# A change to a kernel

A Trainium2 kernel in Tile for eight cores. Each change is traced through the code before it is run; then its result is given, and at the end why.

## The inputs

From the reference program:

~~~python
kernel_name = 'mk_prb_d1_jaxref_r4_6e888b'
~~~

The reference program's inputs, by name, type and shape, before any split over the cores:

~~~text
L0_attn_x: bfloat16 [8, 1024, 256]
L0_attn_Wq: bfloat16 [256, 256]
L0_attn_bq: bfloat16 [256]
L0_attn_Wk: bfloat16 [256, 256]
L0_attn_bk: bfloat16 [256]
L0_attn_Wv: bfloat16 [256, 256]
L0_attn_bv: bfloat16 [256]
L0_attn_Wo: bfloat16 [256, 256]
L0_attn_bo: bfloat16 [256]
L0_ffn_Wg: bfloat16 [256, 8]
L0_ffn_W1: bfloat16 [8, 256, 352]
L0_ffn_W2: bfloat16 [8, 256, 352]
L0_ffn_W3: bfloat16 [8, 352, 256]
L0_ffn_Ws1: bfloat16 [256, 704]
L0_ffn_Ws2: bfloat16 [256, 704]
L0_ffn_Ws3: bfloat16 [704, 256]
~~~

## The kernel

This version passes the check below.

~~~python
import numpy as np
import ml_dtypes
import concourse.bass as bass
import concourse.tile as tile
from concourse import mybir
from concourse.libnrt import PhysicalAddress, get_dma_mask_from_physical, logical_to_physical_core_id
F32 = mybir.dt.float32
BF16 = mybir.dt.bfloat16
I32 = mybir.dt.int32
U32 = mybir.dt.uint32
U16 = mybir.dt.uint16
AF = mybir.ActivationFunctionType
OP = mybir.AluOpType
AX = mybir.AxisListType
EN = mybir.EngineType
NB = 8
WIN = 2
NK = WIN * 128
SHIFT = 60.0
KEYUP = 30.0
CAP = 336
NT = 3
ROWS = 128 * NT
SLOTS = 8 * ROWS
CHUNKS = ((6, 8), (4, 6), (2, 4), (0, 1), (1, 2))
NOSYNC = mybir.DependencyInfo(mybir.DependencyClass.NoSync, mybir.DependencyReason.DATA)
def input_shard_spec():
    return {"L0_attn_x": (("core_a", "core_b", "hbm"), None, None)}
def _consts(nc):
    bf = ml_dtypes.bfloat16
    c = {}
    c["ident"] = np.eye(128, dtype=np.float32)
    c["utri"] = np.triu(np.ones((128, 128), np.float32), 1)
    c["i8"] = np.broadcast_to(np.arange(8), (128, NB, 8))
    c["it24"] = np.broadcast_to(np.arange(8 * NT), (128, 8 * NT))
    c["it128"] = np.broadcast_to(np.arange(128), (128, 128))
    c["blk"] = np.broadcast_to(np.tile(np.arange(NB), 2), (128, 2 * NB))
    p = np.arange(128)
    c["cols"] = np.stack([p, 0.25 * (p // 16 % 2 == 0), 0.25 * (p // 16 % 2 == 1)], 1)
    slope = 2.0 ** (-np.arange(16) / 16.0)
    rel = (1024 - NK + p[:, None] + 128 * np.arange(WIN)[None, :]) - 1023.0
    c["ebias"] = np.exp(rel[:, :, None] * slope + KEYUP).astype(np.float32).astype(bf)
    c["hsel"] = p[:, None] // 16 == np.arange(8)[None, :]
    c["lastb"] = np.broadcast_to((slope.reshape(2, 8, 1) * np.arange(-7, 1)).astype(bf).astype(np.float32), (128, 2, 8, 8))
    cols, at = {}, 0
    parts = []
    for k, v in c.items():
        v2 = np.asarray(v, np.float32).reshape(128, -1)
        cols[k] = (at, v2.shape[1])
        at += v2.shape[1]
        parts.append(v2)
    tab = np.concatenate(parts, 1)
    tab = np.pad(tab, ((0, 0), (0, -tab.shape[1] % 16))).astype(bf)
    rel_d = nc.inline_tensor(np.concatenate([np.arange(1024) - 1023.0, slope]).astype(np.float32).reshape(1, 1040), name="c_rel")
    return nc.inline_tensor(tab, name="c_tab"), tab.shape[1], cols, rel_d
def kernel(tc, ins, outs):
    nc = tc.nc
    w = {k.split("_")[-1]: v for k, v in ins.items()}
    with (
        tc.sbuf_pool(name="big", bufs=1) as big,
        tc.sbuf_pool(name="work", bufs=3) as work,
    ):
        osb = big.tile([128, NB, 256], BF16, name="osb")
        with tc.manual_schedule():
            with tc.psum_pool(name="psa", bufs=1) as ps:
                S = _front(tc, nc, w, big, work, ps, _consts(nc))
            with tc.psum_pool(name="psb", bufs=1, reuse_waits="tile") as ps:
                _experts(tc, nc, big, work, ps, S)
            with tc.psum_pool(name="psc", bufs=1, reuse_waits="tile") as ps:
                _tail(tc, nc, big, work, ps, osb, S)
        with tc.sbuf_pool(name="rv", bufs=1) as rv:
            _gather(tc, nc, outs[0], rv, osb)
class _State:
    pass
class _Guard:
    def __init__(self, nc, big, work, S, hsel, lastb, ident, ones, ov):
        self.nc, self.big, self.work, self.S = nc, big, work, S
        self.hsel, self.lastb, self.ident, self.ones, self.ov = hsel, lastb, ident, ones, ov
    def last_keys(self):
        V, S = self.nc.vector, self.S
        self.kl = self.big.tile([128, 2, 8, 8], BF16, name="kl")
        self.kt = self.big.tile([128, 2, 8], BF16, name="klt")
        for o in range(2):
            V.tensor_tensor(out=self.kt[:, o], in0=S.kT[:, 2 * o, NK - 8:], in1=S.kT[:, 2 * o + 1, NK - 8:], op=OP.add)
        for o in range(2):
            V.tensor_tensor(out=self.kl[:, o], in0=self.hsel.unsqueeze(2).to_broadcast([128, 8, 8]), in1=self.kt[:, o].unsqueeze(1).to_broadcast([128, 8, 8]), op=OP.mult)
        self.lb = self.big.tile([128, NB, 2, 8], F32, name="lb")
    def lower(self, o, alloc):
        V, T, S = self.nc.vector, self.nc.tensor, self.S
        p = alloc((128, 512), F32, "plb")
        pv = p.rearrange("p (b x) -> p b x", b=NB)
        for b in range(NB):
            T.matmul(pv[:, b], S.qT[:, o, b * 128:(b + 1) * 128], self.kl[:, o].rearrange("p h k -> p (h k)"), start=True, stop=True)
        s = self.work.tile([128, NB, 64], F32, name="lbs", bufs=1)
        V.tensor_tensor(out=s[:], in0=pv, in1=self.lastb[:, o].unsqueeze(1).to_broadcast([128, NB, 64]), op=OP.add)
        V.tensor_reduce(out=self.lb[:, :, o], in_=s[:].rearrange("p b (h k) -> p b h k", k=8), axis=AX.X, op=OP.max)
    def norms(self, a, alloc):
        V, T, S = self.nc.vector, self.nc.tensor, self.S
        p = alloc((128, 128), F32, "pn").rearrange("p (b h) -> p b h", b=NB)
        for b in range(NB):
            for o in range(2):
                T.matmul(p[:, b, 8 * o:8 * o + 8], S.sq[a][:, o, b * 128:(b + 1) * 128], self.hsel, start=True, stop=True)
        if a == 0:
            self.qn = self.big.tile([128, NB, 16], F32, name="qn")
            V.tensor_tensor(out=self.qn[:], in0=p, in1=self.km[:].unsqueeze(1).to_broadcast([128, NB, 16]), op=OP.mult)
            return
        kmx = self.big.tile([128, 16], F32, name="kmx")
        V.tensor_reduce(out=kmx[:], in_=p.rearrange("p b h -> p h b"), axis=AX.X, op=OP.max)
        self.kmb = self.big.tile([128, 16], BF16, name="kmb")
        V.tensor_scalar_mul(self.kmb[:], kmx[:], 1.02 / 16)
    def key_norm1(self, alloc):
        V, T = self.nc.vector, self.nc.tensor
        pt = alloc((128, 64), F32, "pkt").bitcast(BF16)[0:16, :]
        T.transpose(pt, self.kmb[:], self.ident)
        kc = self.big.tile([16, 1], F32, name="kc")
        V.tensor_reduce(out=kc[:], in_=pt, axis=AX.X, op=OP.max)
        self.dgk = self.big.tile([16, 16], BF16, name="dgk")
        V.tensor_scalar_mul(self.dgk[:], self.ident[0:16, 0:16], kc[:])
    def key_norm2(self, alloc):
        V, T = self.nc.vector, self.nc.tensor
        pk = alloc((128, 16), F32, "pkm")
        T.matmul(pk, self.ones[0:16, :], self.dgk[:], start=True, stop=True)
        self.km = self.big.tile([128, 16], F32, name="km")
        V.tensor_copy(out=self.km[:], in_=pk)
    def verdict1(self):
        V = self.nc.vector
        t = self.lb[:].rearrange("p b o h -> p b (o h)")
        V.tensor_scalar(out=t, in0=t, scalar1=106.0, scalar2=112.0, op0=OP.add, op1=OP.min)
        t2 = self.big.tile([128, NB, 16], F32, name="t2")
        self.c = self.big.tile([128, 4], F32, name="okc")
        V.tensor_tensor(out=t2[:], in0=t, in1=t, op=OP.mult)
        V.tensor_reduce(out=self.c[:, 1:2], in_=t, axis=AX.XY, op=OP.min)
        V.tensor_tensor(out=t2[:], in0=t2[:], in1=self.qn[:], op=OP.subtract)
        V.tensor_reduce(out=self.c[:, 2:3], in_=self.ov[:], axis=AX.XY, op=OP.max)
        V.tensor_reduce(out=self.c[:, 0:1], in_=t2[:], axis=AX.XY, op=OP.min)
    def verdict2(self):
        V, c = self.nc.vector, self.c
        self.ok = self.big.tile([128, 1], BF16, name="ok")
        V.tensor_scalar(out=c[:, 3:4], in0=c[:, 0:1], scalar1=0.0, scalar2=None, op0=OP.is_ge)
        V.scalar_tensor_tensor(out=c[:, 3:4], in0=c[:, 1:2], scalar=90.0, in1=c[:, 3:4], op0=OP.is_ge, op1=OP.mult)
        V.scalar_tensor_tensor(out=self.ok[:], in0=c[:, 2:3], scalar=0.5, in1=c[:, 3:4], op0=OP.is_lt, op1=OP.mult)
    def verdict3(self, alloc):
        V, T = self.nc.vector, self.nc.tensor
        p = alloc((128, 1), F32, "pok")
        T.matmul(p[0:1, :], self.ok[:], self.ones[:, 0:1], start=True, stop=True)
        ff = self.big.tile([1, 1], F32, name="ff")
        V.tensor_scalar(out=ff[:], in0=p[0:1, :], scalar1=127.5, scalar2=None, op0=OP.is_lt)
        self.flag = self.big.tile([1, 1], I32, name="flag")
        V.tensor_copy(out=self.flag[:], in_=ff[:])
class _Attention:
    def __init__(self, nc, big, work, ps, S, o, bufs, halves=()):
        self.nc, self.work, self.ps, self.S, self.o, self.bufs, self.halves = nc, work, ps, S, o, bufs, halves
        self.units = [(qt, r, jj) for qt in (3, 2, 1, 0) for r in range(2) for jj in range(2)]
        self.sc, self.pt, self.av = {}, {}, {}
    def score(self, u):
        if u >= len(self.units):
            return
        T, S, o = self.nc.tensor, self.S, self.o
        qt, r, jj = self.units[u]
        self.sc[u] = self.ps.tile([128, 2, WIN, 256], F32, name="sc", tag="d", bufs=self.bufs)
        for wi in range(WIN):
            for j2 in range(2):
                rows = slice(64 * jj + 32 * j2, 64 * jj + 32 * j2 + 32)
                T.matmul(self.sc[u][:, j2, wi], S.kT[rows, 2 * o + r, wi * 128:(wi + 1) * 128], S.qT[rows, o, qt * 256:(qt + 1) * 256], start=True, stop=True, tile_position=(rows.start, 0))
    def exp(self, u):
        if u >= len(self.units):
            return
        self.pt[u] = self.work.tile([128, 2, WIN, 256], BF16, name="pt", bufs=5)
        self.nc.scalar.activation(out=self.pt[u][:], in_=self.sc[u][:], func=AF.Exp, bias=self.S.nshift[:, 0:1])
    def weigh(self, u):
        T, S, o = self.nc.tensor, self.S, self.o
        qt, r, jj = self.units[u]
        if jj == 0:
            return
        nh = 2 if qt in self.halves else 1
        if r == 0:
            self.av[qt] = self.ps.tile([128, nh, 2, 256 // nh], F32, name="av", tag="av")
        for wi in range(WIN):
            for j in range(4):
                T.matmul(self.av[qt][32 * j:32 * j + 32, :, r], S.vp[:, wi, 8 * o + 2 * j + r, :], self.pt[u - 1 + j // 2][:, j % 2, wi].rearrange("p (h q) -> p h q", h=nh), start=(wi == 0), stop=(wi == WIN - 1), tile_position=(0, 32 * j))
        if r == 1:
            self.post(qt, nh)
    def post(self, qt, nh):
        V, nb, hs = self.nc.vector, 8 // nh, range(nh)
        t = [self.work.tile([128, 2, nb, 32], F32, name="avt", bufs=2) for h in hs]
        rz = [self.work.tile([128, 2, nb], F32, name="rz", bufs=2) for h in hs]
        u = [self.work.tile([128, nb, 2, 16], BF16, name="un", bufs=2) for h in hs]
        for h in hs:
            V.transpose(out=t[h][:].rearrange("p r b i -> p (r b i)"), in_=self.av[qt][:, h].rearrange("p r q -> p (r q)"))
        for h in hs:
            V.reciprocal(out=rz[h][:], in_=t[h][:, :, :, 16])
        for h in hs:
            V.tensor_tensor(out=u[h][:].rearrange("p b r d -> p r b d"), in0=t[h][:, :, :, 0:16], in1=rz[h][:].unsqueeze(3).to_broadcast([128, 2, nb, 16]), op=OP.mult)
        for h in hs:
            at = qt * 256 + h * 32 * nb
            V.transpose(out=self.S.aT[:, self.o, at:at + 32 * nb], in_=u[h][:].rearrange("p b r d -> p (b r d)"))
    def begin(self):
        self.score(0)
        self.exp(0)
        self.score(1)
    def run(self, gaps, after=None):
        n = len(self.units)
        gaps = list(gaps)
        def gap():
            if gaps:
                for f in gaps.pop(0):
                    f()
        for u in range(n):
            self.exp(u + 1)
            gap()
            self.score(u + 2)
            self.weigh(u)
            if after and u % 4 == 3:
                after(self.units[u][0])
        while gaps:
            gap()
    def score_pair(self, p):
        if 2 * p >= len(self.units):
            return
        T, S, o = self.nc.tensor, self.S, self.o
        qt, r, _ = self.units[2 * p]
        for u in (2 * p, 2 * p + 1):
            self.sc[u] = self.ps.tile([128, 2, WIN, 256], F32, name="sc", tag="d", bufs=self.bufs)
        for wi in range(WIN):
            for j in range(4):
                rows = slice(32 * j, 32 * j + 32)
                T.matmul(self.sc[2 * p + j // 2][:, j % 2, wi], S.kT[rows, 2 * o + r, wi * 128:(wi + 1) * 128], S.qT[rows, o, qt * 256:(qt + 1) * 256], start=True, stop=True, tile_position=(32 * j, 0))
    def run_pairs(self, gaps, last):
        self.score_pair(0)
        for p, (before, mid, behind) in enumerate(gaps):
            self.exp(2 * p)
            self.exp(2 * p + 1)
            for f in before:
                f()
            self.score_pair(p + 1)
            for f in mid:
                f()
            self.weigh(2 * p + 1)
            for f in behind:
                f()
        last()
def _front(tc, nc, w, big, work, ps, cd):
    V, A, G, T = nc.vector, nc.scalar, nc.gpsimd, nc.tensor
    tab_d, ntab, cols, rel_d = cd
    S = _State()
    S.rel_d = rel_d
    def pf(shape=(128, 512), dt=F32, name="pf"):
        return ps.tile(list(shape), dt, name=name, tag="f", bufs=3)
    def small(shape, name, dt=F32):
        return big.tile(list(shape), dt, name=name)
    PAIRS = (3, 2, 0, 1)
    x_sb = big.tile([128, NB, 256], BF16, name="x_sb")
    xv = w["x"][0].rearrange("(b p) c -> p b c", p=128)
    for i in PAIRS:
        nc.sync.dma_start(out=x_sb[:, 2 * i:2 * i + 2, :], in_=xv[:, 2 * i:2 * i + 2, :])
    tab = big.tile([128, ntab], BF16, name="tab")
    A.dma_start(out=tab[:], in_=tab_d[:, :])
    wg = big.tile([128, 2, 8], BF16, name="wg")
    A.dma_start(out=wg[:], in_=w["Wg"].rearrange("(c p) d -> p c d", p=128))
    def tcol(n):
        return tab[:, cols[n][0]:cols[n][0] + cols[n][1]]
    ident, utri, it24, it128, blk = [tcol(n) for n in ("ident", "utri", "it24", "it128", "blk")]
    i8 = tcol("i8").rearrange("p (b e) -> p b e", e=8)
    ebias = tcol("ebias").rearrange("p (w h) -> p w h", h=16)
    wraw = big.tile([128, 3, 2, 256], BF16, name="wraw")
    for i in (1, 0, 2):
        nc.sync.dma_start(out=wraw[:, i], in_=w[("Wq", "Wk", "Wv")[i]].rearrange("(c p) d -> p c d", p=128))
    ws = big.tile([128, 2, 2, 704], BF16, name="ws")
    for i in range(2):
        nc.sync.dma_start(out=ws[:, i], in_=w["Ws%d" % (i + 1)].rearrange("(c p) h -> p c h", p=128))
    w3 = big.tile([128, 8, 3, 256], BF16, name="w3")
    ws3 = big.tile([128, 6, 256], BF16, name="ws3")
    G.memset(w3[0:32, :, 2, :], 0.0)
    G.memset(ws3[0:64, 5, :], 0.0)
    bias = big.tile([4, 128], BF16, name="bias")
    G.dma_start(out=bias[0:2, :], in_=w["bq"].rearrange("(o p) -> o p", p=128))
    G.dma_start(out=bias[2:4, :], in_=w["bv"].rearrange("(o p) -> o p", p=128))
    bo = big.tile([1, 256], BF16, name="bo")
    G.dma_start(out=bo[:], in_=w["bo"].rearrange("(a d) -> a d", a=1))
    mhalf = big.tile([128, NB], F32, name="mhalf")
    V.memset(mhalf[:], -0.5)
    S.nshift = big.tile([128, 2], F32, name="nshift")
    V.memset(S.nshift[:], -SHIFT)
    S.one = big.tile([128, 1], F32, name="one")
    V.memset(S.one[:], 1.0)
    ones = big.tile([128, 128], BF16, name="ones")
    V.memset(ones[:], 1.0)
    junk = big.tile([128, 512], BF16, name="junk")
    V.memset(junk[:], 0.0)
    ue = S.ue = big.tile([128, 6, ROWS], BF16, name="ue")
    V.memset(ue[:, :, CAP:], 0.0)
    def warm(n):
        p = pf((128, 512), F32, "warm")
        for _ in range(n):
            T.matmul(p[:], junk[:, 0:128], junk[:], start=True, stop=True)
    xnd = nc.dram_tensor("xnd", [1024, 256], BF16)
    st = small([128, NB, 6], "st")
    mv = small([128, NB, 2], "mv")
    rstd = small([128, NB], "rstd")
    xn = big.tile([128, NB, 256], BF16, name="xn")
    xT = big.tile([128, 2, 1024], BF16, name="xT", tag="xa")
    xnT = big.tile([128, 2, 1024], BF16, name="xnT")
    col = small([128, 3], "col")
    bc = small([128, 4], "bc")
    def stats(i):
        for b in (2 * i, 2 * i + 1):
            V.bn_stats(out=st[:, b, :], in_=x_sb[:, b, :])
        for b in (2 * i, 2 * i + 1):
            V.bn_aggr(out=mv[:, b, :], in_=st[:, b, :])
        sl = slice(2 * i, 2 * i + 2)
        V.tensor_scalar_add(rstd[:, sl], mv[:, sl, 1], 1e-5)
        G.tensor_tensor(out=rstd[:, sl], in0=rstd[:, sl], in1=mhalf[:, sl], op=OP.pow)
    def norm(i, eng):
        sl = slice(2 * i, 2 * i + 2)
        for b in (2 * i, 2 * i + 1):
            eng.tensor_scalar(out=xn[:, b, :], in0=x_sb[:, b, :], scalar1=mv[:, b, 0:1], scalar2=rstd[:, b:b + 1], op0=OP.subtract, op1=OP.mult)
        nc.sync.dma_start(out=xnd[256 * i:256 * i + 256, :].rearrange("(b p) c -> p b c", p=128), in_=xn[:, sl])
    def flip(src, dst, i, eng=A):
        p = pf((128, 2, 256), BF16, "tp")
        for b in range(2):
            for c in range(2):
                T.transpose(p[:, c, b * 128:(b + 1) * 128], src[:, 2 * i + b, c * 128:(c + 1) * 128], ident)
        (A.copy if eng is A else V.tensor_copy)(out=dst[:, :, i * 256:(i + 1) * 256], in_=p[:])
    k0 = 1024 - NK
    qT = S.qT = big.tile([128, 2, 1024], BF16, name="qT")
    kT = S.kT = big.tile([128, 4, NK], BF16, name="kT")
    vp = S.vp = big.tile([128, WIN, 16, 32], BF16, name="vp")
    pqs = {}
    def qproj(o, h, alloc=pf):
        p = alloc((128, 512), F32, "pq")
        for c in range(2):
            T.matmul(p[:], wraw[:, 0, c, o * 128:(o + 1) * 128], xnT[:, c, h * 512:(h + 1) * 512], start=(c == 0), stop=(c == 1))
        pqs[o, h] = p
    def qout(o, h, eng):
        dst, p = qT[:, o, h * 512:(h + 1) * 512], pqs[o, h]
        if eng is A:
            A.activation(out=dst, in_=p[:], func=AF.Identity, bias=bc[:, o:o + 1])
        else:
            V.tensor_scalar_add(dst, p[:], bc[:, o:o + 1])
    S.sq = [None, big.tile([128, 2, 1024], BF16, name="sqk")]
    def kproj(o, h, alloc=pf):
        p = alloc((128, 512), F32, "pk")
        for c in range(2):
            T.matmul(p[:], wraw[:, 1, c, o * 128:(o + 1) * 128], xnT[:, c, h * 512:(h + 1) * 512], start=(c == 0), stop=(c == 1))
        pqs["k", o, h] = p
    def ksq(o, h):
        A.activation(out=S.sq[1][:, o, h * 512:(h + 1) * 512], in_=pqs["k", o, h][:], func=AF.Square)
    def kout(o, r, eng):
        p = pqs["k", o, 1][:, 512 - NK:]
        if eng is A:
            A.activation(out=kT[:, 2 * o + r, :], in_=p, func=AF.Copy, scale=col[:, 1 + r:2 + r])
        else:
            V.tensor_scalar_mul(kT[:, 2 * o + r, :], p, col[:, 1 + r:2 + r])
    def vproj():
        p = pf((128, 2, 256), F32, "pv")
        for wi in range(WIN):
            for c in range(2):
                T.matmul(p[:, wi], xnT[:, c, k0 + wi * 128:k0 + (wi + 1) * 128], wraw[:, 2, c], start=(c == 0), stop=(c == 1))
        pqs["v"] = p
    def vout(wi):
        V.tensor_tensor(out=vp[:, wi, :, 0:16], in0=pqs["v"][:, wi].rearrange("p (h d) -> p h d", d=16), in1=ebias[:, wi].unsqueeze(2).to_broadcast([128, 16, 16]), op=OP.mult)
    def load12(i):
        nc.sync.dma_start(out=w12[:, i], in_=w["W%d" % (i + 1)].rearrange("e (c p) h -> p e c h", p=128))
    w12 = big.tile([128, 2, 8, 2, 352], BF16, name="w12")
    B3 = [128, NB, 8]
    csum = small([128, 8], "csum")
    lg, t8, t82 = small(B3, "lg"), small(B3, "t8"), small(B3, "t82")
    warm(5)
    for i in PAIRS:
        flip(x_sb, xT, i)
    stats(3)
    V.tensor_copy(out=col[:], in_=tcol("cols"))
    stats(2)
    norm(3, V)
    pbt = pf((128, 4), BF16, "pb")
    T.transpose(pbt[:], bias[:], ident[0:4, 0:4])
    warm(1)
    flip(xn, xnT, 3)
    warm(2)
    stats(0)
    norm(2, V)
    V.tensor_copy(out=bc[:], in_=pbt[:])
    flip(xn, xnT, 2)
    kproj(0, 1)
    stats(1)
    kout(0, 0, V)
    kout(0, 1, V)
    qproj(0, 1)
    qout(0, 1, A)
    V.tensor_copy(out=S.sq[1][:, 0, 512:], in_=pqs["k", 0, 1][:])
    pr = pf((128, 9, 8), F32, "pr")
    for c in range(2):
        T.matmul(pr[:, 8], ones[:], wg[:, c], start=(c == 0), stop=(c == 1))
    for b in range(NB):
        for c in range(2):
            T.matmul(pr[:, b], xT[:, c, b * 128:(b + 1) * 128], wg[:, c], start=(c == 0), stop=(c == 1))
    att = _Attention(nc, big, work, ps, S, 0, 2)
    att.begin()
    vproj()
    V.tensor_copy(out=csum[:], in_=pr[:, 8])
    for wi in range(WIN):
        G.tensor_copy(out=vp[:, wi, :, 16:32], in_=ebias[:, wi].unsqueeze(2).to_broadcast([128, 16, 16]))
    load12(0)
    norm(0, G)
    norm(1, G)
    G.tensor_tensor(out=S.sq[1][:, 0, 512:], in0=S.sq[1][:, 0, 512:], in1=S.sq[1][:, 0, 512:], op=OP.mult)
    load12(1)
    wo = big.tile([128, 2, 256], BF16, name="wo")
    idc = S.idc = big.tile([128, 128], BF16, name="idc")
    G.tensor_copy(out=idc[:], in_=ident)
    for k in range(2):
        nc.sync.dma_start(out=w3[:, :, k, :], in_=w["W3"][:, 128 * k:128 * k + 128].rearrange("e p c -> p e c"))
    nc.sync.dma_start(out=w3[32:128, :, 2, :], in_=w["W3"][:, 256:352].rearrange("e p c -> p e c"))
    nc.sync.dma_start(out=ws3[:, 0:5, :], in_=w["Ws3"][0:640, :].rearrange("(k p) c -> p k c", p=128))
    nc.sync.dma_start(out=ws3[64:128, 5, :], in_=w["Ws3"][640:704, :])
    nc.sync.dma_start(out=wo[:], in_=w["Wo"].rearrange("(o p) c -> p o c", p=128))
    V.tensor_tensor(out=t8[:], in0=csum[:].unsqueeze(1).to_broadcast(B3), in1=mv[:, :, 0].unsqueeze(2).to_broadcast(B3), op=OP.mult)
    V.tensor_tensor(out=lg[:], in0=pr[:, 0:8], in1=t8[:], op=OP.subtract)
    top = small(B3, "top")
    idx = small(B3, "idx", U32)
    for b in range(NB):
        V.max(out=top[:, b], in_=lg[:, b])
    vout(0)
    vout(1)
    for b in range(NB):
        V.max_index(out=idx[:, b], in_max=top[:, b], in_values=lg[:, b])
    P2 = [128, 2, NB]
    idf = small(P2, "idf")
    V.tensor_copy(out=idf[:], in_=idx[:, :, 0:2].rearrange("p b k -> p k b"))
    m = small([128, 2, NB, 8], "m")
    for k in range(2):
        V.tensor_tensor(out=m[:, k], in0=i8, in1=idf[:, k].unsqueeze(2).to_broadcast(B3), op=OP.is_equal)
    mb = small([128, NB * 8], "mb", BF16)
    V.tensor_tensor(out=mb[:].rearrange("p (b e) -> p b e", e=8), in0=m[:, 0], in1=m[:, 1], op=OP.add)
    pos, q, ov, sp, st_, slot = [small(P2, n) for n in ("pos", "q", "ov", "sp", "st_", "slot")]
    sloti = S.sloti = small(P2, "sloti", I32)
    nt = 8 * NT
    oht = big.tile([128, 2 * NB, nt], BF16, name="oht")
    ohp = big.tile([128, 2 * NB, 128], BF16, name="ohp", tag="oh")
    tr = big.tile([128, 2 * NB, 2, nt], BF16, name="tr")
    spb, stb = small([128, 2 * NB], "spb", BF16), small([128, 2 * NB], "stb", BF16)
    tokf, toki = small([128, nt], "tokf"), small([128, nt], "toki", I32)
    xgs = S.xgs = big.tile([128, nt, 256], BF16, name="xgs")
    def dispatch1():
        pp = pf((128, NB * 8), F32, "pp")
        T.matmul(pp[:], utri, mb[:], start=True, stop=False)
        for s in range(1, NB):
            T.matmul(pp[:, 8 * s:], ones[:], mb[:, 0:64 - 8 * s], start=False, stop=(s == NB - 1))
        for k in range(2):
            V.tensor_tensor(out=(t8, t82)[k][:], in0=pp[:].rearrange("p (b e) -> p b e", e=8), in1=m[:, k], op=OP.mult)
        for k in range(2):
            V.reduce_sum(out=pos[:, k], in_=(t8, t82)[k][:], axis=AX.X)
        V.tensor_scalar(out=q[:], in0=pos[:], scalar1=127.5, scalar2=None, op0=OP.is_gt)
        V.tensor_scalar(out=ov[:], in0=pos[:], scalar1=float(CAP) - 0.5, scalar2=None, op0=OP.is_gt)
        V.scalar_tensor_tensor(out=q[:], in0=pos[:], scalar=255.5, in1=q[:], op0=OP.is_gt, op1=OP.add)
        V.scalar_tensor_tensor(out=spb[:].rearrange("p (k b) -> p k b", k=2), in0=q[:], scalar=-128.0, in1=pos[:], op0=OP.mult, op1=OP.add)
        V.scalar_tensor_tensor(out=st_[:], in0=idf[:], scalar=float(NT), in1=q[:], op0=OP.mult, op1=OP.add)
        V.scalar_tensor_tensor(out=stb[:].rearrange("p (k b) -> p k b", k=2), in0=ov[:], scalar=-128.0, in1=st_[:], op0=OP.mult, op1=OP.add)
    def dispatch1b(k):
        V.tensor_tensor(out=ohp[:, 8 * k:8 * k + 8], in0=it128.unsqueeze(1).to_broadcast([128, NB, 128]), in1=spb[:, 8 * k:8 * k + 8].unsqueeze(2).to_broadcast([128, NB, 128]), op=OP.is_equal)
    def dispatch1c():
        V.tensor_tensor(out=oht[:], in0=it24.unsqueeze(1).to_broadcast([128, 2 * NB, nt]), in1=stb[:].unsqueeze(2).to_broadcast([128, 2 * NB, nt]), op=OP.is_equal)
        V.tensor_tensor(out=tr[:, :, 0], in0=oht[:], in1=blk.unsqueeze(2).to_broadcast([128, 2 * NB, nt]), op=OP.mult)
        V.tensor_scalar_mul(tr[:, :, 1], oht[:], col[:, 0:1])
    def dispatch2():
        pt_ = pf((128, 2, nt), F32, "ptok")
        for i in range(2 * NB):
            T.matmul(pt_[:].rearrange("p a t -> p (a t)"), ohp[:, i], tr[:, i].rearrange("p a t -> p (a t)"), start=(i == 0), stop=(i == 2 * NB - 1))
        V.tensor_scalar_mul(tokf[:], pt_[:, 0], 128.0)
        V.tensor_tensor(out=toki[:], in0=tokf[:], in1=pt_[:, 1], op=OP.add)
        for t in range(nt):
            G.indirect_dma_start(out=xgs[:, t], out_offset=None, in_=xnd[:, :], in_offset=bass.IndirectOffsetOnAxis(ap=toki[:, t:t + 1], axis=0))
    pg = S.pg = small([128, 2, NB], "pg")
    dl = small([128, NB], "dl")
    def gates1():
        V.tensor_tensor(out=dl[:], in0=top[:, :, 1], in1=top[:, :, 0], op=OP.subtract)
        V.tensor_tensor(out=dl[:], in0=dl[:], in1=rstd[:], op=OP.mult)
    def gates1b():
        A.activation(out=pg[:, 1], in_=dl[:], func=AF.Exp)
    def gates2():
        V.tensor_scalar_add(dl[:], pg[:, 1], 1.0)
        V.reciprocal(out=pg[:, 0], in_=dl[:])
        V.tensor_tensor(out=pg[:, 1], in0=pg[:, 1], in1=pg[:, 0], op=OP.mult)
        V.scalar_tensor_tensor(out=slot[:], in0=idf[:], scalar=float(ROWS), in1=pos[:], op0=OP.mult, op1=OP.add)
        V.tensor_scalar_min(slot[:], slot[:], float(SLOTS - 1))
        V.tensor_copy(out=sloti[:], in_=slot[:])
    tg = big.tile([128, 2 * NB, 2, nt], BF16, name="tg", tag="tr")
    hl = big.tile([128, 2, 2 * NB], BF16, name="hl")
    gs = S.gs = small([128, nt], "gs")
    def gates3():
        p2 = pg[:].rearrange("p k b -> p (k b)")
        V.tensor_copy(out=hl[:, 0], in_=p2)
        V.tensor_tensor(out=hl[:, 1], in0=p2, in1=hl[:, 0], op=OP.subtract)
        for i in range(2):
            V.tensor_tensor(out=tg[:, :, i], in0=oht[:], in1=hl[:, i].unsqueeze(2).to_broadcast([128, 2 * NB, nt]), op=OP.mult)
    def gates4(alloc):
        p = alloc((128, 2 * nt), F32, "pgs")
        for i in range(2 * NB):
            T.matmul(p, ohp[:, i], tg[:, i].rearrange("p a t -> p (a t)"), start=(i == 0), stop=(i == 2 * NB - 1))
        V.tensor_copy(out=gs[:], in_=p[:, 0:nt])
        V.tensor_tensor(out=gs[:], in0=gs[:], in1=p[:, nt:], op=OP.add)
    hh = S.hh = big.tile([128, 6, 2, 512], BF16, name="hh", tag="hy")
    def half_h(i, eng=V):
        k, which = i // 2, i % 2
        a = min(128 * k, 576)
        p = pf((128, 512), F32, "ph")
        for c in range(2):
            T.matmul(p[:], ws[:, which, c, a:a + 128], xnT[:, c, 512:1024], start=(c == 0), stop=(c == 1))
        (A.copy if eng is A else V.tensor_copy)(out=hh[:, k, which], in_=p[:])
    bvr = big.tile([128, 2, 128], BF16, name="bvr")
    def residual1():
        for o in range(2):
            V.tensor_copy(out=bvr[:, o], in_=bc[:, 2 + o:3 + o].to_broadcast([128, 128]))
    def residual2(alloc):
        p = alloc((128, 256), F32, "pc")
        for o in range(2):
            T.matmul(p[:], bvr[:, o], wo[:, o], start=(o == 0), stop=False)
        T.matmul(p[:], ones[0:1, :], bo[:], start=False, stop=True)
        cvec = small([128, 256], "cvec")
        V.tensor_copy(out=cvec[:], in_=p[:])
        xb = S.xb = big.tile([128, NB, 256], F32, name="xb")
        G.tensor_tensor(out=xb[:], in0=x_sb[:], in1=cvec[:].unsqueeze(1).to_broadcast([128, NB, 256]), op=OP.add)
    def square_q():
        sq = S.sq[0] = big.tile([128, 2, 1024], BF16, name="sqq", tag="oh")
        for o in range(2):
            G.tensor_tensor(out=sq[:, o], in0=qT[:, o], in1=qT[:, o], op=OP.mult)
    S.aT = big.tile([128, 2, 1024], BF16, name="aT", tag="xa")
    hhs = [lambda i=i: half_h(i, A if i in (2, 4, 5, 8, 11) else V) for i in range(12)]
    gaps = [
        [hhs[0], hhs[1]],
        [hhs[2]],
        [dispatch1, lambda: flip(xn, xnT, 0)],
        [lambda: flip(xn, xnT, 1), hhs[3]],
        [lambda: dispatch1b(0), lambda: qproj(0, 0), lambda: qout(0, 0, A)],
        [lambda: dispatch1b(1), hhs[4]],
        [dispatch1c, hhs[5]], [hhs[6]], [dispatch2, gates1, hhs[7]], [hhs[8]], [hhs[9], gates1b], [hhs[10]], [hhs[11]],
        [gates2], [lambda: gflip(0)], [],
    ]
    def gflip(e):
        S.xgTs[e] = _expert_tokens(T, V.tensor_copy, work, pf((128, 2, CAP), BF16, "tg"), S, e)
    def later(e, k, alloc):
        tasks = {
            (0, 1): [gates3, lambda: kproj(1, 1, alloc), lambda: kout(1, 0, A), lambda: kout(1, 1, A), lambda: ksq(1, 1)],
            (0, 2): [lambda: kproj(0, 0, alloc), lambda: ksq(0, 0)],
            (1, 0): [lambda: gates4(alloc), lambda: kproj(1, 0, alloc), lambda: ksq(1, 0)],
            (1, 1): [lambda: qproj(1, 1, alloc), lambda: qout(1, 1, A), guard.last_keys],
            (1, 2): [lambda: qproj(1, 0, alloc), lambda: qout(1, 0, V)],
            (2, 0): [square_q],
            (2, 1): [lambda: guard.lower(0, alloc)],
            (2, 2): [lambda: guard.norms(1, alloc)],
            (3, 0): [residual1],
            (3, 1): [lambda: guard.key_norm1(alloc)],
            (3, 2): [lambda: residual2(alloc)],
            (4, 0): [lambda: guard.key_norm2(alloc)],
            (4, 1): [lambda: guard.lower(1, alloc)],
            (4, 2): [lambda: guard.norms(0, alloc)],
            (5, 1): [guard.verdict1],
            (5, 2): [guard.verdict2],
            (7, 0): [lambda: guard.verdict3(alloc)],
        }
        for f in tasks.get((e, k), []):
            f()
    guard = S.guard = _Guard(nc, big, work, S, tcol("hsel"), tcol("lastb").rearrange("p (o x) -> p o x", o=2), ident, ones, ov)
    S.later = later
    S.ident, S.xgTs = ident, {}
    S.wraw, S.col, S.m = wraw, col, m
    att.run(gaps)
    S.ident, S.ws, S.ws3, S.w12, S.w3, S.wo, S.xnT = ident, ws, ws3, w12, w3, wo, xnT
    return S
def _expert_tokens(T, eng, work, p, S, e):
    for t in range(NT):
        n = min(128, CAP - 128 * t)
        for c in range(2):
            T.transpose(p[:, c, t * 128:t * 128 + n], S.xgs[0:n, e * NT + t, c * 128:(c + 1) * 128], S.ident[0:n, 0:n])
    x = work.tile([128, 2, CAP], BF16, name="xgT", bufs=3)
    eng(out=x[:], in_=p[:])
    return x
def _experts(tc, nc, big, work, ps, S):
    V, A, G, T = nc.vector, nc.scalar, nc.gpsimd, nc.tensor
    def ph(name="ph"):
        return ps.tile([128, 512], F32, name=name, tag="h", bufs=5)
    def py(shape=(128, 512), dt=F32, name="py"):
        return ps.tile(list(shape), dt, name=name, tag="y", bufs=3)
    S.yt = nc.dram_tensor("yt", [SLOTS, 256], BF16)
    ue = S.ue
    xgTs, yes = S.xgTs, {}
    def flip(e):
        if e >= 8:
            return
        p = ps.tile([128, 2, CAP], BF16, name="tg", tag="h", bufs=5) if e in (2, 3, 4, 5) else py((128, 2, CAP), BF16, "tg")
        xgTs[e] = _expert_tokens(T, A.copy, work, p, S, e)
    def products(lhs1, lhs2, rhs, n):
        p1, p2 = ph(), ph()
        for p, lhs in ((p1, lhs1), (p2, lhs2)):
            for c in range(2):
                T.matmul(p[:, 0:n], lhs(c), rhs(c), start=(c == 0), stop=(c == 1))
        return p1, p2
    def gate(p1, p2, n, u):
        s = work.tile([128, 512], BF16, name="s", bufs=3)
        A.activation(out=s[:, 0:n], in_=p1, func=AF.Silu)
        V.tensor_tensor(out=u, in0=s[:, 0:n], in1=p2, op=OP.mult)
    S.us = big.tile([128, 2, 6, 512], BF16, name="us")
    def down(e, t):
        if e < 0:
            return
        if t == 0:
            yes[e] = work.tile([128, NT, 256], BF16, name="ye", bufs=3)
        y = py((128, 256), F32, "y")
        for k in range(3):
            T.matmul(y[:], ue[:, 3 * (e % 2) + k, t * 128:(t + 1) * 128], S.w3[:, e, k], start=(k == 0), stop=(k == 2))
        g = S.gs[:, e * NT + t:e * NT + t + 1]
        if t == 1:
            A.activation(out=yes[e][:, t], in_=y[:], func=AF.Copy, scale=g)
        else:
            V.tensor_scalar_mul(yes[e][:, t], y[:], g)
        if t == NT - 1:
            nc.sync.dma_start(out=S.yt[e * ROWS:(e + 1) * ROWS, :].rearrange("(t p) c -> p t c", p=128), in_=yes[e][:])
    A.activation(out=S.nshift[:, 1:2], in_=S.nshift[:, 0:1], func=AF.Silu)
    early = py((128, 2, CAP), BF16, "tg")
    for e in range(8):
        for k in range(3):
            S.later(e, k, lambda shape, dt, name: ph(name)[:, 0:shape[1]])
            a = (0, 128, 224)[k]
            p1, p2 = products(lambda c: S.w12[:, 0, e, c, a:a + 128], lambda c: S.w12[:, 1, e, c, a:a + 128], lambda c: xgTs[e][:, c, :], CAP)
            gate(p1[:, 0:CAP], p2[:, 0:CAP], CAP, ue[:, 3 * (e % 2) + k, 0:CAP])
            down(e - 1, k)
            if e == 0 and k == 0:
                xgTs[1] = _expert_tokens(T, A.copy, work, early, S, 1)
        flip(e + 2)
        if e < 6:
            gate(S.hh[:, e, 0], S.hh[:, e, 1], 512, S.us[:, 1, e])
    prods = {}
    def shared(k):
        a = min(128 * k, 576)
        prods[k] = products(lambda c: S.ws[:, 0, c, a:a + 128], lambda c: S.ws[:, 1, c, a:a + 128], lambda c: S.xnT[:, c, 0:512], 512)
    def shared_gate(k):
        p1, p2 = prods[k]
        if k < 4:
            return gate(p1[:], p2[:], 512, S.us[:, 0, k])
        if k == 4:
            A.activation(out=S.nshift[:, 1:2], in_=S.nshift[:, 0:1], func=AF.Exp)
        t = work.tile([128, 512], BF16, name="s", bufs=3)
        A.activation(out=t[:], in_=p1[:], func=AF.Tanh, scale=0.5)
        h = work.tile([128, 512], F32, name="avt", bufs=2)
        V.scalar_tensor_tensor(out=h[:], in0=t[:], scalar=1.0, in1=p1[:], op0=OP.add, op1=OP.mult)
        V.scalar_tensor_tensor(out=S.us[:, 0, k], in0=h[:], scalar=0.5, in1=p2[:], op0=OP.mult, op1=OP.mult)
    shared(0)
    for t in range(NT):
        down(7, t)
    ysl = S.ysl = big.tile([128, NB, 2, 256], BF16, name="ysl", tag="hy")
    for b in (6, 7, 4, 5, 2, 3, 0, 1):
        for k in range(2):
            G.indirect_dma_start(out=ysl[:, b, k], out_offset=None, in_=S.yt[:, :], in_offset=bass.IndirectOffsetOnAxis(ap=S.sloti[:, k, b:b + 1], axis=0))
    flag = nc.values_load(S.guard.flag[0:1, 0:1], min_val=0, max_val=1)
    shared(1)
    shared_gate(0)
    with tc.If(flag > 0):
        with tc.sbuf_pool(name="fb", bufs=1) as fb:
            _robust(tc, nc, fb, py, S)
    for k in range(2, 6):
        shared(k)
        shared_gate(k - 1)
    shared_gate(5)
def _robust(tc, nc, fb, py, S):
    V, A, G, T = nc.vector, nc.scalar, nc.gpsimd, nc.tensor
    rel = fb.tile([128, 1040], F32, name="rel")
    nc.sync.dma_start(out=rel[:], in_=S.rel_d[:, :].to_broadcast([128, 1040]))
    hs = fb.tile([128, 8], F32, name="hs")
    V.tensor_scalar_mul(hs[:], S.guard.hsel, 0.25)
    vf = fb.tile([128, NB, 256], BF16, name="vf")
    ao = fb.tile([128, NB, 256], BF16, name="ao")
    km = fb.tile([128, 1024], BF16, name="kmask")
    def at(t, *i):
        t = t[(slice(None),) + tuple(bass.ds(j, 1) for j in i)]
        return t.rearrange("p %s c -> p (%s c)" % (("a b"[:2 * len(i) - 1],) * 2))
    with tc.For_i(0, NB) as b:
        p = py((128, 256), F32, "pvf")
        for c in range(2):
            T.matmul(p[:], S.xnT[:, c, bass.ds(b * 128, 128)], S.wraw[:, 2, c], start=(c == 0), stop=(c == 1))
        A.copy(out=at(vf, b), in_=p[:])
    with tc.For_i(0, 2) as o:
        kf = fb.tile([128, 1024], BF16, name="kf")
        for h in range(2):
            p = py(name="pkf")
            for c in range(2):
                T.matmul(p[:], S.wraw[:, 1, c, bass.ds(o * 128, 128)], S.xnT[:, c, h * 512:(h + 1) * 512], start=(c == 0), stop=(c == 1))
            A.copy(out=kf[:, h * 512:(h + 1) * 512], in_=p[:])
        with tc.For_i(0, 8) as hl:
            V.tensor_scalar_mul(km[:], kf[:], hs[:, bass.ds(hl, 1)])
            hc = bass.ds(hl * 16 + o * 128, 16)
            with tc.For_i(0, NB) as b:
                s = fb.tile([128, 1024], F32, name="sf", bufs=1)
                for k in range(2):
                    p = py(name="psf")
                    T.matmul(p[:], at(S.qT[:, :, bass.ds(b * 128, 128)], o), km[:, k * 512:(k + 1) * 512], start=True, stop=True)
                    sl = slice(k * 512, (k + 1) * 512)
                    V.scalar_tensor_tensor(out=s[:, sl], in0=rel[:, sl], scalar=rel[:, bass.ds(hl + o * 8 + 1024, 1)], in1=p[:], op0=OP.mult, op1=OP.add)
                st = fb.tile([128, 3], F32, name="stf", bufs=2)
                V.reduce_max(out=st[:, 0:1], in_=s[:], axis=AX.X)
                V.tensor_scalar_mul(st[:, 1:2], st[:, 0:1], -1.0)
                pr = fb.tile([128, 1024], BF16, name="prf", bufs=1)
                A.activation(out=pr[:], in_=s[:], func=AF.Exp, bias=st[:, 1:2])
                V.reduce_sum(out=st[:, 0:1], in_=pr[:], axis=AX.X)
                V.reciprocal(out=st[:, 2:3], in_=st[:, 0:1])
                pt = py((128, 8, 128), BF16, "ptf")
                for k in range(NB):
                    T.transpose(pt[:, k], pr[:, k * 128:(k + 1) * 128], S.ident)
                prT = fb.tile([128, 8, 128], BF16, name="prT", bufs=1)
                A.copy(out=prT[:], in_=pt[:])
                po = py((128, 16), F32, "pof")
                for k in range(NB):
                    T.matmul(po[:], prT[:, k], vf[:, k, hc], start=(k == 0), stop=(k == NB - 1))
                V.tensor_scalar_mul(at(ao[:, :, hc], b), po[:], st[:, 2:3])
    with tc.For_i(0, NB) as b:
        pt = py((128, 2, 128), BF16, "ptf")
        aob = at(ao, b)
        for c in range(2):
            T.transpose(pt[:, c], aob[:, c * 128:(c + 1) * 128], S.ident)
        aoT = fb.tile([128, 2, 128], BF16, name="aoT", bufs=1)
        A.copy(out=aoT[:], in_=pt[:])
        p = py((128, 256), F32, "pwf")
        for c in range(2):
            T.matmul(p[:], aoT[:, c], S.wo[:, c], start=(c == 0), stop=(c == 1))
        xb = at(S.xb, b)
        V.tensor_tensor(out=xb, in0=p[:], in1=xb, op=OP.add)
    gate = fb.tile([128, 2, NB, 8], F32, name="gatef")
    for k in range(2):
        V.tensor_tensor(out=gate[:, k], in0=S.m[:, k], in1=S.pg[:, k].unsqueeze(2).to_broadcast([128, NB, 8]), op=OP.mult)
    V.tensor_tensor(out=gate[:, 0], in0=gate[:, 0], in1=gate[:, 1], op=OP.add)
    with tc.For_i(0, 2) as h:
        with tc.For_i(0, 8) as e:
            u = fb.tile([128, 3, 512], BF16, name="uf", bufs=1)
            for k in range(3):
                a = (0, 128, 224)[k]
                p1, p2 = py(), py()
                for i, p in ((0, p1), (1, p2)):
                    for c in range(2):
                        T.matmul(p[:], at(S.w12[:, i, :, c, a:a + 128], e), S.xnT[:, c, bass.ds(h * 512, 512)], start=(c == 0), stop=(c == 1))
                A.activation(out=u[:, k], in_=p1[:], func=AF.Silu)
                V.tensor_tensor(out=u[:, k], in0=u[:, k], in1=p2[:], op=OP.mult)
            for i in range(4):
                p = py((128, 256), F32, "pyf")
                for k in range(3):
                    T.matmul(p[:], u[:, k, i * 128:(i + 1) * 128], at(S.w3[:, :, k], e), start=(k == 0), stop=(k == 2))
                xb = at(S.xb, h * 4 + i)
                V.scalar_tensor_tensor(out=xb, in0=p[:], scalar=gate[:, 0, bass.ds(h * 4 + i, 1), bass.ds(e, 1)].rearrange("p a b -> p (a b)"), in1=xb, op0=OP.mult, op1=OP.add)
    V.memset(S.idc[:], 0.0)
    V.memset(S.one[:], 0.0)
    V.memset(S.wo[:], 0.0)
    V.memset(S.qT[:, 1], 0.0)
    V.memset(S.aT[:, 0], 0.0)
def _tail(tc, nc, big, work, ps, osb, S):
    V, A, G, T = nc.vector, nc.scalar, nc.gpsimd, nc.tensor
    ysl = S.ysl
    bases, accs = {}, {}
    def base_a(b):
        qt = b // 2
        if qt == 0:
            if b == 0:
                bases[0] = ps.tile([128, 2, 512], F32, name="base", tag="d", bufs=3)[:, :, 0:256]
        elif b % 2 == 0:
            bases[qt] = ps.tile([128, 2, 256], F32, name="base", tag="f", bufs=1)
        y = bases[qt][:, b % 2]
        for k in range(6):
            T.matmul(y, S.us[:, b // 4, k, (b % 4) * 128:(b % 4 + 1) * 128], S.ws3[:, k], start=(k == 0 and (b % 2 == 0 or qt == 0)), stop=False)
        T.matmul(y, S.aT[:, 0, b * 128:(b + 1) * 128], S.wo[:, 0], start=False, stop=False)
    def routed(b):
        for k in range(2):
            T.matmul(bases[b // 2][:, b % 2], S.idc[:], ysl[:, b, k], start=False, stop=False)
    def routed_sum(qt, ks=(0, 1)):
        sl = slice(2 * qt, 2 * qt + 2)
        for k in ks:
            V.scalar_tensor_tensor(out=S.xb[:, sl], in0=ysl[:, sl, k], scalar=S.one[:, 0:1], in1=S.xb[:, sl], op0=OP.mult, op1=OP.add)
    def fin(qt, n=1):
        if qt == 3:
            for b in (6, 7):
                routed(b)
        for b in (2 * qt, 2 * qt + 1):
            T.matmul(bases[qt][:, b % 2], S.aT[:, 1, b * 128:(b + 1) * 128], S.wo[:, 1], start=False, stop=(b % 2 == 1 or n == 2))
        for i in range(n):
            lo, hi = 2 * i // n, 2 * (i + 1) // n
            sl = slice(2 * qt + lo, 2 * qt + hi)
            V.tensor_tensor(out=osb[:, sl], in0=bases[qt][:, lo:hi], in1=S.xb[:, sl], op=OP.add)
    def B(b):
        return lambda: base_a(b)
    def F(qt):
        return lambda: fin(qt)
    def R(qt, ks=(0, 1)):
        return lambda: routed_sum(qt, ks)
    gaps = [([], [], [B(6)]), ([B(7)], [], []), ([R(2)], [], []), ([F(3)], [], []), ([B(4), R(1)], [B(5)], []),
            ([F(2)], [], [B(2)]), ([R(0, (0,))], [B(3), F(1)], [R(0, (1,))]), ([], [], [B(0), B(1)])]
    _Attention(nc, big, work, ps, S, 1, 3, halves=(0,)).run_pairs(gaps, lambda: fin(0, 2))
def _gather(tc, nc, out, big, osb):
    recv = big.tile([128, 7, NB, 256], BF16, name="recv")
    ov = out.rearrange("r (b p) c -> r p b c", p=128)
    with tc.collective(replica_groups=[list(range(8))], shared_outs=[recv[:]], sems=len(CHUNKS)) as cc:
        for arm in tc.SwitchCoreId([EN.Pool, EN.SP], n=256):
            rank = arm.logical % 8
            base = arm.logical - rank
            phys = [logical_to_physical_core_id(base + r, arm.node_id_4, trn_type="TRN2") for r in range(8)]
            masks = [get_dma_mask_from_physical(phys[r], phys[0]) for r in range(8)]
            if rank == 0:
                cc.wait_entry_barrier(synchronizes=[recv[:]])
                for q, (lo, hi) in enumerate(CHUNKS):
                    nc.sync.dma_start(out=ov[0][:, lo:hi], in_=osb[:, lo:hi])
                    cc.wait_inc(cc.sems[q], sum(bin(m).count("1") for m in masks[1:]), acquire=[recv[:, :, lo:hi]])
                    for b in range(lo, hi):
                        nc.sync.dma_start(out=out[1:8, b * 128:(b + 1) * 128, :].rearrange("r p c -> p r c"), in_=recv[:, :, b])
            else:
                dst = PhysicalAddress.from_phys(phys[0], node_id=arm.node_id_4)
                for q, (lo, hi) in enumerate(CHUNKS):
                    cc.remote_dma(recv[:, rank - 1, lo:hi], osb[:, lo:hi], remote_sem=cc.sems[q], pid=dst.pnc, routing_id=dst.rid, dma_engine_mask=masks[rank])
~~~

## The check

Each version is built for the chip and then run in the instruction-level simulator with its race detector on. The run must end, and the outputs must be finite and agree with the reference within bounds. A version can fail by a data race, a semaphore race, a deadlock, NaN or inf, wrong values, a read of memory that it has not written, or a refusal by the build. The simulator fills memory that was never written with NaN and refuses most reads of bytes that still belong to an earlier tile. Tile gives a tile its slot at its first write; tiles of one tag take their slots in the order in which the code first writes them, while other ready work may be reordered; a deadlock over slots is found when the kernel is built.

## Change 1, to the kernel above

~~~diff
--- before.py
+++ after.py
@@ -642,8 +642,8 @@
         t = work.tile([128, 512], BF16, name="s", bufs=3)
         A.activation(out=t[:], in_=p1[:], func=AF.Tanh, scale=0.5)
         h = work.tile([128, 512], F32, name="avt", bufs=2)
-        V.scalar_tensor_tensor(out=h[:], in0=t[:], scalar=1.0, in1=p1[:], op0=OP.add, op1=OP.mult)
-        V.scalar_tensor_tensor(out=S.us[:, 0, k], in0=h[:], scalar=0.5, in1=p2[:], op0=OP.mult, op1=OP.mult)
+        V.scalar_tensor_tensor(out=h[:], in0=p1[:], scalar=0.5, in1=p2[:], op0=OP.mult, op1=OP.mult)
+        V.scalar_tensor_tensor(out=S.us[:, 0, k], in0=t[:], scalar=1.0, in1=h[:], op0=OP.add, op1=OP.mult)
     shared(0)
     for t in range(NT):
         down(7, t)
~~~

### Trace

1. The diff has one hunk, inside `shared_gate(k)` on the path for k = 4 and 5. The first vector instruction changes from `h = (t + 1) * p1` to `h = (p1 * 0.5) * p2`. The second changes from `us = (h * 0.5) * p2` to `us = (t + 1) * h`. Buffers touched: `t` (tag "s", BF16, SBUF), `h` (tag "avt", F32, SBUF), `p1` and `p2` (PSUM, tag "h", 5 bufs), `S.us[:, 0, k]` (BF16, SBUF). No pool, tag, semaphore or shape changes.

2. Algebra. `t = tanh(p1/2)`, and silu(p1) = p1 * (1 + t) / 2. Old result: (t+1) * p1 * 0.5 * p2. New result: (t+1) * (p1 * 0.5 * p2). The two products are equal. `scalar_tensor_tensor` computes (in0 op0 scalar) op1 in1, as `dispatch1` uses it with `in0=q, scalar=-128.0, in1=pos, op0=mult, op1=add`. In the new second line, in0 = t, op0 = add with 1.0, then op1 = mult with h, giving (t+1)*h. Rounding differs only in fp32 for `h`, and the final write rounds to BF16 in both forms.

3. Operand legality, first new instruction: `in0=p1[:]`, `in1=p2[:]`. Where do both live? `shared(k)` stores `prods[k] = products(...)`, and `products` begins `p1, p2 = ph(), ph()`. `ph` is `ps.tile([128, 512], F32, name=name, tag="h", bufs=5)`, with `ps` opened by `tc.psum_pool(name="psb", ...)`. Both tensor inputs are therefore PSUM tiles of 2048 bytes per partition, one bank each.

4. Is a vector instruction with two PSUM tensor inputs allowed? The Trainium skill's page "PSUM — Partial Sum Buffer" states that a VectorE instruction may take at most one tensor input from PSUM, and that with two the chip reads the second as zeros without reporting an error. The exemptions are pointer scalars and the match-value pairs; `scalar=0.5` is an immediate and `p2` is a full 512-column tensor, so neither exemption applies.

5. Does any other vector instruction of the passing code take two PSUM inputs, which would weaken the reading? `gate(p1, p2, ...)` reads `s` from SBUF and `p2` from PSUM; for the `S.hh` call both are SBUF. `gates4` first copies `p[:, 0:nt]` to `gs`, then adds `p[:, nt:]` to `gs`. `dispatch2` copies the first half to `tokf`, then adds `pt_[:, 1]`. `_robust` routes `rel` (SBUF) with `p`. Each keeps one PSUM input, the copies in `gates4` and `dispatch2` being split just that way. The removed lines also had one each: `t` with `p1`, then `h` with `p2`.

6. First trip of the changed path, k = 4. `shared(4)` is issued, then `shared_gate(3)` on the `gate` path, then `shared(5)` and `shared_gate(4)`. At that point tiles for k = 4 and 5 are live: four of five slots in tag "h". `p1` and `p2` of k = 4 are distinct tiles, so two banks are read by one instruction. The last trip, k = 5, repeats it. The instruction is outside `tc.If`, so it is always built and always executed.

7. Second new instruction: in0 `t` BF16 in SBUF, in1 `h` F32 in SBUF, output BF16 in SBUF. Both inputs start at partition 0, so the quadrant condition is met. `t` is written by the Tanh activation and `h` by the preceding vector line, each before its read.

8. Lifetimes and ordering. Is `p2` released earlier, or `p1` later, in a way that blocks a slot? `p1` is now last read by the first vector line, as before, and `p2` one instruction earlier than before. The slot for `shared(k+1)` needs nothing from `h`, and Tile derives the waits from the accesses. No cycle arises. The "avt" ring of two holds one `h` per call.

9. How would the fault be met? If accepted by the builder, the second PSUM input would read as zero on the chip, giving `h = 0` and `us` columns for k = 4 and 5 of zero: finite, wrong values. The check runs the build first, and an operand combination the engine cannot take is what its refusal covers. The printed lines do not show the builder's own test for this operand rule, so the choice between refusal and wrong values stays slightly open. The static location of both operands is known at build time.

10. Weighing. The algebra, dtypes, SBUF reads and slots hold. The one fault is the first new instruction with `p1` and `p2` both in PSUM, certain on every schedule. The forecast is a refusal by the build on that instruction, with wrong values as the next possibility.

Verdict before the run: the build refuses it (chance of passing: 4 in 100).

### Result

The version was refused by the build.

~~~text
AssertionError: scalar_tensor_tensor: in0 and in1 cannot both be in PSUM; an instruction reads at most one non-scalar input from PSUM (copy one to SBUF first)
~~~

## Trying a fix

Steps 3, 4 and 10 found this fault: the message's `in0` and `in1` are `p1[:]` and `p2[:]`, both tag "h" PSUM tiles. A repair must supply one from SBUF; copying `p2` into `h` first keeps the new product free of `t`.

~~~diff
--- before.py
+++ after.py
@@ -643,5 +643,6 @@
         A.activation(out=t[:], in_=p1[:], func=AF.Tanh, scale=0.5)
         h = work.tile([128, 512], F32, name="avt", bufs=2)
-        V.scalar_tensor_tensor(out=h[:], in0=p1[:], scalar=0.5, in1=p2[:], op0=OP.mult, op1=OP.mult)
+        V.tensor_copy(out=h[:], in_=p2[:])
+        V.scalar_tensor_tensor(out=h[:], in0=p1[:], scalar=0.5, in1=h[:], op0=OP.mult, op1=OP.mult)
         V.scalar_tensor_tensor(out=S.us[:, 0, k], in0=t[:], scalar=1.0, in1=h[:], op0=OP.add, op1=OP.mult)
     shared(0)
~~~

Each vector line now has at most one PSUM input, and the fp32 copy leaves the product's value unchanged. The product overwrites `h` at exactly the addresses it reads, as `gates4` does with `gs`. No tile or slot is added. The small risk is that the Tanh activation and the vector product both read the bank of `p1` with no data dependence between them; Tile should serialize that pair. A pass is expected. Chance of passing: 94 in 100.

The patched version passed the check.

The run confirms that the build accepts the patched instructions and that the check passes; the patched version was not run on a chip. The patch cures the fault: `p2` reaches the product through `h` in SBUF, and the product still does not read `t`, as the change intended. It gives up the count of two vector instructions, adding a copy for k = 4 and 5.

## Why change 1 failed

The deciding rule is that a VectorE instruction may take at most one tensor input from PSUM. The build's assertion enforces it for this instruction, and the Trainium skill's PSUM page states it for the engine. Before the change, `t` and then `h`, both in SBUF, kept the two PSUM tiles in separate instructions. The regrouping was refused for where its operands lie, not for its value.

On a chip. The build refuses this version, so no program exists and nothing reaches a chip.

The trace in hindsight. The forecast was right. Steps 3 and 4 decided it, and both hold. One small slip is in step 5: "`dispatch2` copies the first half to `tokf`". That line is `V.tensor_scalar_mul(tokf[:], pt_[:, 0], 128.0)`, a scaling by 128; its point, one PSUM input per instruction, stands. Step 9 left open whether the builder tests this rule, because that test is not in the printed lines; the result settles that it does. The trace named no second fault, and the passing run of the patched version shows none behind the first.

To carry over. When a change regroups a product or swaps operands of a two-tensor VectorE instruction, trace each tensor input to the pool that allocated it and check that at most one is in PSUM, even where the algebra is unchanged.
